# Two transformer layers: cross-attention and gated feed-forward, partly in fp8

A Trainium2 kernel in raw Bass, and a series of changes to it. Each change is traced through the code, then its result is given.

The kernel runs two layers over 16 row tiles of 128 rows. Layer 0 attention is a software-pipelined loop over tiles, its feed-forward runs over four groups of four tiles, layer 1 attention runs over eight tile pairs with eight steps each, and a last feed-forward runs over groups again. The sync queue loads weights and context, the tensor engine multiplies into PSUM banks, and Scalar, Vector and Pool split, normalise and evacuate. SBUF is laid out as a stack: a closed `ExitStack` gives its columns to later buffers, so the order of the `sb` calls decides which buffers share bytes. Counting semaphores order the engines, the DMAs and the reuse of shared bytes.

## The inputs

The reference program's inputs, by name, type and shape:

~~~text
x: float32 [32, 64, 256]
ctx_1024: float32 [32, 64, 128]
L0_xattn_Wq: float32 [256, 256]
L0_xattn_bq: float32 [256]
L0_xattn_Wk: float32 [128, 256]
L0_xattn_bk: float32 [256]
L0_xattn_Wv: float32 [128, 256]
L0_xattn_bv: float32 [256]
L0_xattn_Wkv_dca: float32 [128, 512]
L0_xattn_bkv_dca: float32 [512]
L0_xattn_qn_w: float32 [16]
L0_xattn_qn_b: float32 [16]
L0_xattn_kn_w: float32 [16]
L0_xattn_kn_b: float32 [16]
L0_xattn_kn_dca_w: float32 [16]
L0_xattn_kn_dca_b: float32 [16]
L0_xattn_Wo: float32 [256, 256]
L0_xattn_bo: float32 [256]
L0_ffn_gate_w: float32 [256, 768]
L0_ffn_up_w: float32 [256, 768]
L0_ffn_down_w: float32 [768, 256]
L0_ffn_gate_scale: float32 [768]
L0_ffn_up_scale: float32 [768]
L0_ffn_down_scale: float32 [256]
L1_xattn_Wq: float32 [256, 2048]
L1_xattn_Wk: float32 [128, 2048]
L1_xattn_Wv: float32 [128, 2048]
L1_xattn_Wo: float32 [2048, 256]
L1_xattn_gq: float32 [128]
L1_xattn_gk: float32 [128]
L1_ffn_w_gating: float32 [2, 256, 1024]
L1_ffn_w_linear: float32 [1024, 256]
~~~

## The kernel

This version passes the check below. Parts that the changes do not touch are left out, as marked.

~~~python
from contextlib import ExitStack
import numpy as np
import concourse.bass as bass
from concourse import mybir
F32 = mybir.dt.float32
F32R = mybir.dt.float32r
BF16 = mybir.dt.bfloat16
F8 = mybir.dt.float8e4
U32 = mybir.dt.uint32
U16 = mybir.dt.uint16
ALU = mybir.AluOpType
ACT = mybir.ActivationFunctionType
AX = mybir.AxisListType
P = 128
B, S, D, CD = 32, 64, 256, 128
ROWS = B * S
NT = ROWS // P
KD = D // P
PER = P // S
H = 16
LN_EPS = 1e-5
HD0 = D // H
DCA = 16
MAIN = S - DCA
QK_EPS = 1e-6
SCALE0 = HD0 ** -0.5
PAD = 32
GRP = P // PAD
NCH = H // GRP
I0 = 768
J0 = I0 // P
GT = 4
GR = GT * P
NG = NT // GT
DH = 128
RMS_EPS = 1e-5
SCALE1 = DH ** -0.5
HC = 4
TS = H // HC
NP = NT // 2
NS = 2 * TS
# ... lines 42 to 46 left out
W_CHUNK = 256
W0_CHUNKS = W0_COLS // W_CHUNK
W_PIECE = 1024
W_PIECES = W1_COLS // W_PIECE
NU = NP * NS
W2_CHUNKS = W2_COLS // W_CHUNK
W2_FIRST = 6
ROOTS = [(0, 0, 4), (0, 4, 4), (0, 8, 4), (0, 12, 4)] + [(phase, GT * g, GT) for phase in (1, 2, 3) for g in range(NG)]
def rooted(phase, t):
    return 1 + next(n for n, (p, t0, k) in enumerate(ROOTS) if p == phase and t0 <= t < t0 + k)
E4M3_LEAST = 2.0 ** -6
E4M3_IN_BF16 = 1.5 * 2.0 ** 4
RSQRT_MAGIC = float(0x5F3759DF)
def after(eng, sem, count):
    if isinstance(count, int) and count <= 0:
        return
    eng.wait_ge(sem, count)
def run_steps(first, last, step):
    for i in range(first, last):
        step(i, i % 2)
def run_units(step, pair):
    def one_pair(p, pp):
        for s in range(NS):
            if s == 1:
                pair(p, pp)
            step(p, NS * p + s, s, pp)
    for p in range(NP):
        one_pair(p, p % 2)
    for s in range(4):
        step(NP, NU + s, s, 0)
def run_groups(steps, step):
    for g in range(NG):
        for j in range(steps):
            step(g, j, j % 2)
def live(i, n):
    return not isinstance(i, int) or 0 <= i < n
def build(nc, A, out):
# ... lines 84 to 86 left out
    ctx_dram = ctx_rows.rearrange("(t p) d -> t p d", p=P)
    root = ExitStack()
    with root:
        def sb(stack, name, shape, dt=F32):
            return stack.enter_context(nc.sbuf_tensor(name, shape, dt))
        def sem(name):
            return root.enter_context(nc.semaphore(name))
        banks = root.enter_context(nc.psum_tensor("banks", [P, 8 * 512], F32))
        bank = [banks[:, 512 * k:512 * (k + 1)] for k in range(8)]
        z_banks = banks[:, 4 * 512:6 * 512].rearrange("p (h n) -> p h n", h=2)[:, :, 0:HC // 2 * P]
        x_sb = sb(root, "x_sb", [P, NT, D])
        ident = sb(root, "ident", [P, P])
        ones_col = sb(root, "ones_col", [P, 1])
        three_half = sb(root, "three_half", [P, 1])
        row_stats = sb(root, "row_stats", [P, NT, 2])
        row_bn = sb(root, "row_bn", [P, NT, 6])
        row_rstd = sb(root, "row_rstd", [P, NT, 1])
        row_v = sb(root, "row_v", [P, GT])
        minus_half = sb(root, "minus_half", [P, 1])
        row_eps = sb(root, "row_eps", [P, 1])
        rnd = sb(root, "rnd", [P, 2, W_CHUNK])
        gate_sc = sb(root, "gate_sc", [P, J0])
        up_sc = sb(root, "up_sc", [P, J0])
        down_sc = sb(root, "down_sc", [P, D])
        gq_gk = sb(root, "gq_gk", [P, 2])
        w2 = sb(root, "w2", [P, W2_COLS], BF16)
        w2_gu = w2[:, 0:KD * 2 * I1].rearrange("p (k s n) -> p k s n", k=KD, s=2)
        w2_down = w2[:, KD * 2 * I1:W2_COLS].rearrange("p (j n) -> p j n", j=J1)
        sr = ExitStack()
        w0_raw = sb(sr, "w0_raw", [P, W0_COLS])
        wraw = sb(sr, "wraw", [P, 2 * D + 2 * D + KD * D])
        sr.close()
        w1_hi = sb(root, "w1_hi", [P, W1_COLS], F32R)
        w1_lo = sb(root, "w1_lo", [P, W1_COLS], F32R)
        w1_q = [w[:, 0:KD * H * DH].rearrange("p (k n) -> p k n", k=KD) for w in (w1_hi, w1_lo)]
        w1_k = [w[:, KD * H * DH:W1_COLS] for w in (w1_hi, w1_lo)]
        s0 = ExitStack()
        w0 = sb(s0, "w0", [P, W0_COLS], F32R)
        w0_gu = w0[:, 0:KD * 2 * I0].rearrange("p (k s n) -> p k s n", k=KD, s=2)
        w0_down = w0[:, KD * 2 * I0:W0_COLS].rearrange("p (j n) -> p j n", j=J0)
        s0.close()
        m_lo = sb(root, "m_lo", [P, H, D], F32R)
        w2_raw = sb(root, "w2_raw", [P, 2, W_CHUNK])
        sa = ExitStack()
        wq_hi = sb(sa, "wq_hi", [P, KD, D], F32R)
        wq_lo = sb(sa, "wq_lo", [P, KD, D], F32R)
        wkv_hi = sb(sa, "wkv_hi", [P, 2, 2, D], F32R)
        wkv_lo = sb(sa, "wkv_lo", [P, 2, 2, D], F32R)
        bo_bc = sb(sa, "bo_bc", [P, D])
        bqk = sb(sa, "bqk", [P, 2, D])
        bv = sb(sa, "bv", [P, D])
        ln_w = sb(sa, "ln_w", [P, 2, HD0])
        ln_b = sb(sa, "ln_b", [P, 2, HD0])
        a_xhat = sb(sa, "a_xhat", [P, 2, D])
        a_ctx = sb(sa, "a_ctx", [P, 2, CD])
        a_xT_hi = sb(sa, "a_xT_hi", [P, 2, KD, P], F32R)
        a_xT_lo = sb(sa, "a_xT_lo", [P, 2, KD, P], F32R)
        a_cT_hi = sb(sa, "a_cT_hi", [P, 2, 2, PER, 2, S], F32R)
        a_cT_lo = sb(sa, "a_cT_lo", [P, 2, 2, PER, 2, S], F32R)
        qk_cent = sb(sa, "qk_cent", [P, 2 * H, HD0])
        qk_sq = sb(sa, "qk_sq", [P, 2 * H, HD0])
# ... lines 148 to 153 left out
        qkT = sb(sa, "qkT", [P, 2, NCH, P])
        v_blk = sb(sa, "v_blk", [P, 2, PER, H // 2, 2 * HD0])
        prob = sb(sa, "prob", [P, 2, H, S])
        smax = sb(sa, "smax", [P, 2, H])
# ... lines 158 to 160 left out
        o_rows = sb(sa, "o_rows", [P, D])
        oT = sb(sa, "oT", [P, KD, P])
        wo0 = sb(sa, "wo0", [P, KD, D])
        sa.close()
        xT_hi = sb(root, "xT_hi", [P, KD, ROWS], F32R)
        xT_lo = sb(root, "xT_lo", [P, KD, ROWS], F32R)
        sf = ExitStack()
        silu = sb(sf, "silu", [P, 2, GR])
        hid = sb(sf, "hid", [P, 2, GR])
        hid_hi = sb(sf, "hid_hi", [P, 2, GR], F32R)
        hid_lo = sb(sf, "hid_lo", [P, 2, GR], F32R)
        y_tmp = sb(sf, "y_tmp", [P, GT, D])
        above_sa = sb(sf, "above_sa", [P, 4672])
        w1_raw = sb(sf, "w1_raw", [P, W1_COLS])
        f_xhat = sb(sf, "f_xhat", [P, GT, D])
        c_xhat = sb(sf, "c_xhat", [P, GT, D])
        sf.close()
        sm = ExitStack()
        m_hi = sb(sm, "m_hi", [P, H, D], F32R)
        sv = ExitStack()
        wv_raw = w1_raw[:, 0:H * DH].rearrange("p (h n) -> p h n", h=H)
        wo_raw = w1_raw[:, H * DH:H * (DH + D)].rearrange("p (h n) -> p h n", h=H)
        above_y = sb(sv, "above_y", [P, GT, D])
        wvT = sb(sv, "wvT", [P, 4, CD])
        sv.close()
        sc = ExitStack()
        c_ctx = sb(sc, "c_ctx", [P, 2, 2, CD])
        k_ctx = sb(sc, "k_ctx", [P, 2, 2, PER, CD])
        c_ctx_hi = sb(sc, "c_ctx_hi", [P, 2, 2, PER, CD], F32R)
        c_ctx_lo = sb(sc, "c_ctx_lo", [P, 2, 2, PER, CD], F32R)
        c_cT_hi = sb(sc, "c_cT_hi", [P, 2, 2, P], F32R)
        c_cT_lo = sb(sc, "c_cT_lo", [P, 2, 2, P], F32R)
        gk_q = sb(sc, "gk_q", [P, 1])
        qT = sb(sc, "qT", [P, 2, HC, P])
        q_rows = sb(sc, "q_rows", [P, HC, DH])
        q_sq = sb(sc, "q_sq", [P, HC, DH])
        k_sq = sb(sc, "k_sq", [P, HC, DH])
        k_sc = sb(sc, "k_sc", [P, 2, HC, DH])
        kT = sb(sc, "kT", [P, 2, HC, P])
        sums = sb(sc, "sums", [P, 2, 2 * HC])
        half1 = sb(sc, "half1", [P, 2 * HC])
        rstd1 = sb(sc, "rstd1", [P, 2, 2 * HC])
        tmp1 = sb(sc, "tmp1", [P, 2 * HC])
        pr = sb(sc, "pr", [P, 2, HC, S])
        pmax = sb(sc, "pmax", [P, HC])
        psums = sb(sc, "psums", [P, HC])
        pinv = sb(sc, "pinv", [P, 2, HC])
        p_n = sb(sc, "p_n", [P, 2, HC, S])
        pT_hi = sb(sc, "pT_hi", [P, HC // 2, P], F32R)
        pT_lo = sb(sc, "pT_lo", [P, HC // 2, P], F32R)
        z_hi = sb(sc, "z_hi", [P, HC, P], F32R)
        z_lo = sb(sc, "z_lo", [P, HC, P], F32R)
        sc.close()
        sm.close()
        sd = ExitStack()
        xT8 = sb(sd, "xT8", [P, KD, ROWS], F8)
        d_xhat = sb(sd, "d_xhat", [P, 2, D])
        gate_b = sb(sd, "gate_b", [P, 2, GR], BF16)
        gelu_b = sb(sd, "gelu_b", [P, 2, GR], BF16)
        up_b = sb(sd, "up_b", [P, 2, GR], BF16)
        hid_b = sb(sd, "hid_b", [P, 2, GR], BF16)
        h_pow = sb(sd, "h_pow", [P, GR], BF16)
        h_magic_b = sb(sd, "h_magic_b", [P, GR], BF16)
        h_sum = sb(sd, "h_sum", [P, GR], BF16)
        hid8 = sb(sd, "hid8", [P, 2, GR], BF16)
        y_b = sb(sd, "y_b", [P, 2, D], BF16)
        sd.close()
        x_first, x_in, w_in, bias_in = sem("x_first"), sem("x_in"), sem("w_in"), sem("bias_in")
        consts = sem("consts")
        zeros = sem("zeros")
# ... lines 231 to 267 left out
        c_xhat_ready, cxT_done, cxT_hi, cxT_lo = sem("c_xhat_ready"), sem("cxT_done"), sem("cxT_hi"), sem("cxT_lo")
        cT_done, cT_hi, cT_lo, ctx_split = sem("cT_done"), sem("cT_hi"), sem("cT_lo"), sem("ctx_split")
        k_done, k_sq_ready, k_sum_ready, k_scaled = sem("k_done"), sem("k_sq_ready"), sem("k_sum_ready"), sem("k_scaled")
        q_done, qT_ready, q_sq_ready, q_sum_ready = sem("q_done"), sem("qT_ready"), sem("q_sq_ready"), sem("q_sum_ready")
# ... lines 272 to 287 left out
        k_bank = (bank[1], bank[7])
        block = root.enter_context(nc.Block())
        A_FIRST, A_LAST = -1, NT + 2
        GUESS_N, NEWT_N, AFF_N = 4, 12, 4
        LN_N = 1 + GUESS_N
        BIAS_DMAS = 4 + PER * (4 + 2 + 4)
        def clip_u(n):
            return min(n, NU) if isinstance(n, int) else n
        def clip(n):
            return min(n, NT) if isinstance(n, int) else n
        def newton_steps(eng, done, base, y, half, tmp, first=0, last=NEWT_N):
            for n in range(first, last, 4):
                if n:
                    eng.wait_ge(done, base + n)
                eng.tensor_tensor(tmp, y, y, ALU.mult).then_inc(done, 1)
                eng.wait_ge(done, base + n + 1)
                eng.tensor_tensor(tmp, tmp, half, ALU.mult).then_inc(done, 1)
                eng.wait_ge(done, base + n + 2)
                eng.tensor_tensor(tmp, three_half[:, :].to_broadcast(tmp.shape), tmp, ALU.subtract).then_inc(done, 1)
                eng.wait_ge(done, base + n + 3)
                eng.tensor_tensor(y, y, tmp, ALU.mult).then_inc(done, 1)
        def first_guess(eng, done, base, half, var_sum, scale, eps, y):
            eng.tensor_scalar(half, var_sum, scale * 0.5, eps * 0.5, ALU.mult, ALU.add).then_inc(done, 1)
            eng.tensor_scalar(y, var_sum, scale, eps, ALU.mult, ALU.add).then_inc(done, 1)
            eng.wait_ge(done, base + 2)
            eng.tensor_scalar(y.bitcast(U32), y.bitcast(U32), 1, None, ALU.logical_shift_right).then_inc(done, 1)
            eng.wait_ge(done, base + 3)
            eng.tensor_scalar(y.bitcast(U32), y.bitcast(U32), -1.0, RSQRT_MAGIC, ALU.mult, ALU.add).then_inc(done, 1)
        def weights_in(eng, g, j):
            u, chunks = J0 * g + j, W_PIECE // W_CHUNK
            if u % chunks == 0:
                eng.wait_ge(piece_in[u // chunks], 16)
        def e4m3_magic(eng, done, base, w, magic):
            eng.tensor_scalar(magic.bitcast(U32), w.bitcast(U32), 0x7F800000, None, ALU.bitwise_and).then_inc(done, 1)
            eng.wait_ge(done, base + 1)
            eng.tensor_scalar(magic, magic, E4M3_LEAST, 1.5 * 2.0 ** 20, ALU.max, ALU.mult).then_inc(done, 1)
        def moments(dve, phase, t0, n):
            for t in range(t0, t0 + n):
                dve.wait_ge(row_steps, NT * phase + t + 1)
                dve.bn_aggr(row_stats[:, t, :], row_bn[:, t, :]).then_inc(row_aggr, 1)
        def roots(pool, phase, t0):
            n = rooted(phase, t0)
            tiles = bass.ds(t0, GT)
            pool.wait_ge(row_aggr, NT * phase + t0 + GT)
            pool.tensor_tensor(row_v[:, :], row_stats[:, tiles, 1], row_eps[:, :].to_broadcast([P, GT]), ALU.add).then_inc(row_added, 1)
            pool.wait_ge(row_added, n)
            pool.tensor_tensor(row_rstd[:, tiles, 0], row_v[:, :], minus_half[:, :].to_broadcast([P, GT]), ALU.pow).then_inc(row_ready, 1)
        def bias(eng, dst, src):
            eng.dma_start(dst, src).then_inc(bias_in, 16)
        def bias_rows(eng, b):
            main, dca = slice(b * S, b * S + MAIN), slice(b * S + MAIN, (b + 1) * S)
            for half, name in enumerate(("L0_xattn_bk", "L0_xattn_bv")):
                both = A[name].rearrange("(h two d) -> two h d", two=2, d=HD0)
                heads = slice(half * H // 2, (half + 1) * H // 2)
                bias(eng, bqk[main, 1, :].rearrange("p (h d) -> p h d", d=HD0)[:, heads, :], both[0].partition_broadcast(MAIN))
                bias(eng, bv[main, :].rearrange("p (h d) -> p h d", d=HD0)[:, heads, :], both[1].partition_broadcast(MAIN))
            bias(eng, bqk[dca, 1, :], A["L0_xattn_bkv_dca"][0:D].partition_broadcast(DCA))
            bias(eng, bv[dca, :], A["L0_xattn_bkv_dca"][D:2 * D].partition_broadcast(DCA))
            for dst, name in ((ln_w, "w"), (ln_b, "b")):
                bias(eng, dst[main, 1, :], A["L0_xattn_kn_" + name].partition_broadcast(MAIN))
                bias(eng, dst[dca, 1, :], A["L0_xattn_kn_dca_" + name].partition_broadcast(DCA))
        @block.sync
        def _(sp):
            sp.dma_start(x_sb[:, 0:GT, :], x_dram[:, 0:GT, :]).then_inc(x_first, 16)
            sp.dma_start(wraw[:, 0:D], A["L0_xattn_Wk"]).then_inc(w_in, 16)
            sp.dma_start(wraw[:, D:2 * D], A["L0_xattn_Wv"]).then_inc(w_in, 16)
            sp.dma_start(wraw[:, 2 * D:4 * D], A["L0_xattn_Wkv_dca"]).then_inc(w_in, 16)
            sp.dma_start(wraw[:, 4 * D:6 * D].rearrange("p (k n) -> p k n", k=KD),
                         A["L0_xattn_Wq"].rearrange("(k p) n -> p k n", p=P)).then_inc(w_in, 16)
            sp.dma_start(wo0[:, :, :], A["L0_xattn_Wo"].rearrange("(k p) n -> p k n", p=P)).then_inc(w_in, 16)
            for t in range(2):
                sp.dma_start(a_ctx[:, t, :], ctx_dram[t]).then_inc(ctx_in[t], 16)
            sp.dma_start(x_sb[:, GT:NT, :], x_dram[:, GT:NT, :]).then_inc(x_in, 16)
            bias_rows(sp, 1)
            for s, name in enumerate(("L0_ffn_gate_w", "L0_ffn_up_w")):
                sp.dma_start(w0_raw[:, 0:KD * 2 * I0].rearrange("p (k s n) -> p k s n", k=KD, s=2)[:, :, s, :],
                             A[name].rearrange("(k p) n -> p k n", p=P)).then_inc(w0_in, 16)
            sp.dma_start(w0_raw[:, KD * 2 * I0:W0_COLS].rearrange("p (j n) -> p j n", j=J0),
                         A["L0_ffn_down_w"].rearrange("(j p) n -> p j n", p=P)).then_inc(w0_in, 16)
            sp.dma_start(gate_sc[:, :], A["L0_ffn_gate_scale"].rearrange("(j p) -> p j", p=P),
                         allow_slow_non_contiguous=True).then_inc(sc_in, 16)
            sp.dma_start(up_sc[:, :], A["L0_ffn_up_scale"].rearrange("(j p) -> p j", p=P),
                         allow_slow_non_contiguous=True).then_inc(sc_in, 16)
            sp.dma_start(down_sc[:, :], A["L0_ffn_down_scale"].partition_broadcast(P)).then_inc(sc_in, 16)
            def step(i, k):
                t = i + 1
                if live(t, NT) and live(t - 2, NT):
                    sp.wait_ge(xT_done, t - 1)
                    sp.dma_start(a_ctx[:, (k + 1) % 2, :], ctx_dram[t]).then_inc(ctx_in[(k + 1) % 2], 16)
            run_steps(A_FIRST, A_LAST, step)
            wide = [A["L1_xattn_Wq"][k * P:(k + 1) * P, :] for k in range(KD)] + [A["L1_xattn_Wk"]]
            for piece in range(W_PIECES):
                cols = slice(piece * W_PIECE, (piece + 1) * W_PIECE)
                half = slice(piece % 2 * W_PIECE, (piece % 2 + 1) * W_PIECE)
                sp.dma_start(w1_raw[:, cols], wide[piece // 2][:, half]).then_inc(piece_in[piece], 16)
            sp.wait_ge(w1_lo_ready, H * DH // W_CHUNK)
            sp.dma_start(wv_raw, A["L1_xattn_Wv"].rearrange("p (h n) -> p h n", h=H)).then_inc(wvo_in, 16)
            for half in range(2):
                hs = slice(half * H // 2, (half + 1) * H // 2)
                sp.wait_ge(w1_lo_ready, (H * DH + (half + 1) * H // 2 * D) // W_CHUNK)
                sp.dma_start(wo_raw[:, hs, :], A["L1_xattn_Wo"].rearrange("(h p) n -> p h n", p=P)[:, hs, :]).then_inc(wvo_in, 16)
            for n, name in enumerate(("gq", "gk")):
                sp.dma_start(gq_gk[:, n:n + 1], A["L1_xattn_" + name].rearrange("(p n) -> p n", n=1)).then_inc(g_in, 16)
            sp.wait_ge(m_lo_ready, H // 2)
            def load(p, pp):
                after(sp, cT_done, p - 1)
                after(sp, ctx_split, p - 1)
                rows = ctx_rows[p * 2 * P:(p + 1) * 2 * P, :].rearrange("(a r) d -> r a d", a=2)
                sp.dma_start(c_ctx[:, pp, :, :], rows).then_inc(c_ctx_in[pp], 16)
                keys = ctx_rows[p * 2 * P:(p + 1) * 2 * P, :].rearrange("(a b r) d -> r a b d", a=2, b=PER)
                for half in range(2):
                    sp.dma_start(k_ctx[half * S:(half + 1) * S, pp, :, :, :], keys).then_inc(k_ctx_in[pp], 16)
            gu = [A["L1_ffn_w_gating"][s][k * P:(k + 1) * P, :] for k in range(KD) for s in range(2)]
            down = A["L1_ffn_w_linear"].rearrange("(j p) n -> j p n", p=P)
            def load_w2(c):
                per = I1 // W_CHUNK
                part = gu[c // per][:, c % per * W_CHUNK:(c % per + 1) * W_CHUNK] if c < 2 * KD * per else down[c - 2 * KD * per]
                after(sp, w2_ready, c - 1)
                sp.dma_start(w2_raw[:, c % 2, :], part).then_inc(w2_in[c % 2], 16)
            load(0, 0)
            load(1, 1)
            load_w2(0)
            load_w2(1)
            load(2, 0)
            for c in range(2, W2_CHUNKS):
                p, s = divmod(W2_FIRST + 2 * c - 2, NS)
                if s == 2 and p + 2 < NP:
                    load(p + 2, p % 2)
                load_w2(c)
            for g in range(NG):
                rows = slice(GT * g, GT * (g + 1))
                sp.wait_ge(d_updated, GT * (g + 1))
                sp.dma_start(out_dram[:, rows, :], x_sb[:, rows, :]).then_inc(stored, 16)
            sp.wait_ge(stored, NG * 16)
        @block.gpsimd
        def _(pool):
            pool.memset(ident[:, :], 0.0).then_inc(consts, 1)
            pool.memset(ones_col[:, :], 1.0).then_inc(consts, 1)
            pool.memset(three_half[:, :], 1.5).then_inc(consts, 1)
            pool.memset(minus_half[:, :], -0.5).then_inc(consts, 1)
            pool.memset(row_eps[:, :], LN_EPS).then_inc(consts, 1)
            pool.wait_ge(consts, 5)
# ... lines 430 to 435 left out
            roots(pool, 0, 0)
            pool.wait_ge(bias_in, BIAS_DMAS * 16)
            pool.wait_ge(zeros, 4)
            def step(i, k):
                par, nxt = k % 2, (k + 1) % 2
                t = i + 1
                if live(t, NT):
                    pool.wait_ge(xhat_ready, t + 1)
                    pool.tensor_tensor(x_sb[:, t, :], x_sb[:, t, :], bo_bc[:, :], ALU.add).then_inc(x_biased, 1)
                t = i
                if live(t, NT):
                    pool.wait_ge(scaled, t + 1)
                    after(pool, t_done, t - 1)
                    for s in range(2):
                        heads = qk_norm[:, s * H:(s + 1) * H, :]
                        pool.tensor_tensor(heads, heads, ln_w[:, s, :].unsqueeze(1).to_broadcast([P, H, HD0]),
                                           ALU.mult).then_inc(affine, 1)
                    for s in range(2):
                        pool.wait_ge(affine, AFF_N * t + 1 + s)
                        pool.tensor_tensor(
                            qk_pad[:, par, s, :, :, 0:HD0].rearrange("p c g d -> p g c d"),
                            qk_norm[:, s * H:(s + 1) * H, :].rearrange("p (g c) d -> p g c d", g=GRP),
                            ln_b[:, s, :].unsqueeze(1).unsqueeze(1).to_broadcast([P, GRP, NCH, HD0]),
                            ALU.add).then_inc(affine, 1)
                c = i
                if live(c, W0_CHUNKS):
                    pool.wait_ge(magic_steps, 2 * c + 2)
                    cols = bass.ds(c * W_CHUNK, W_CHUNK)
                    magic = rnd[:, par, :]
                    pool.tensor_tensor(w0_raw[:, cols], w0_raw[:, cols], magic, ALU.add).then_inc(w0_steps, 1)
# ... lines 466 to 468 left out
                if live(t, NT):
                    pool.wait_ge(inv_ready, t + 1)
                    for seg, (lo, hi) in enumerate(((0, MAIN), (MAIN, S))):
                        pool.tensor_tensor(prob[:, nxt, :, lo:hi], prob[:, nxt, :, lo:hi],
                                           sinv[:, nxt, seg, :].unsqueeze(2).to_broadcast([P, H, hi - lo]), ALU.mult).then_inc(prob_ready, 1)
# ... lines 474 to 483 left out
            def step(g, j, par):
                u = J0 * g + j
                cols = bass.ds(u * W_CHUNK, W_CHUNK)
                weights_in(pool, g, j)
                pool.wait_ge(w1_hi_ready, u + 1)
                pool.tensor_tensor(w1_lo[:, cols], w1_raw[:, cols], w1_hi[:, cols].bitcast(F32), ALU.subtract).then_inc(w1_lo_ready, 1)
                pool.wait_ge(hid_hi_ready, u + 1)
                after(pool, down_done, u - 1)
                pool.tensor_tensor(hid_lo[:, par, :], hid[:, par, :], hid_hi[:, par, :].bitcast(F32), ALU.subtract).then_inc(hid_lo_ready, 1)
                if j == 3 and g > 0:
                    roots(pool, 2, GT * (g - 1))
            run_groups(J0, step)
            roots(pool, 2, NT - GT)
            def step(p, i, s, pp):
# ... lines 498 to 505 left out
                if 0 <= c < W2_CHUNKS:
                    cols = slice(c * W_CHUNK, (c + 1) * W_CHUNK)
                    if not odd:
                        pool.wait_ge(w2_magic, 2 * (c + 1))
                        pool.tensor_tensor(w2_raw[:, c % 2, :], w2_raw[:, c % 2, :], rnd[:, c % 2, :], ALU.add).then_inc(w2_added, 1)
                    else:
                        pool.wait_ge(w2_added, c + 1)
                        pool.tensor_tensor(w2[:, cols], w2_raw[:, c % 2, :], rnd[:, c % 2, :], ALU.subtract).then_inc(w2_ready, 1)
                if live(i, NU + 1):
                    pool.wait_ge(guess1, GUESS_N * (i + 1))
# ... lines 516 to 524 left out
            def pair(p, pp):
                pool.wait_ge(ctx_hi_ready, p + 1)
                pool.tensor_tensor(c_ctx_lo[:, pp, :, :, :], k_ctx[:, pp, :, :, :], c_ctx_hi[:, pp, :, :, :].bitcast(F32), ALU.subtract).then_inc(ctx_split, 1)
            run_units(step, pair)
            roots(pool, 3, NT - GT)
        @block.vector
        def _(dve):
# ... lines 532 to 536 left out
            def centre(base, views, sums):
                n = len(views)
                for view, total in zip(views, sums):
                    dve.tensor_reduce(total, view, AX.X, ALU.add).then_inc(centred, 1)
                dve.wait_ge(centred, base + n)
                dve.tensor_scalar(qk_mean[:, :], qk_mean[:, :], 1.0 / HD0, None, ALU.mult).then_inc(centred, 1)
                if n > 1:
                    dve.tensor_scalar(qk_half[:, :], qk_half[:, :], 1.0 / HD0, None, ALU.mult).then_inc(centred, 1)
                dve.wait_ge(centred, base + n + (2 if n > 1 else 1))
                for view, total in zip(views, sums):
                    dve.tensor_tensor(view, view, total.unsqueeze(2).to_broadcast(view.shape), ALU.subtract).then_inc(centred, 1)
# ... lines 548 to 561 left out
            def normalised(t, k):
                after(dve, xT_done, t - 1)
                dve.wait_ge(row_ready, rooted(0, t))
                dve.tensor_scalar(a_xhat[:, k, :], x_sb[:, t, :], row_stats[:, t, 0:1], row_rstd[:, t, :],
                                  ALU.subtract, ALU.mult).then_inc(xhat_ready, 1)
            normalised(0, 0)
            def normal(t, to, done, turned):
                phase = 1 if to is f_xhat else 2
                dve.wait_ge(row_ready, rooted(phase, t))
                after(dve, turned, (t - GT) // 2 + 1)
                dve.tensor_scalar(to[:, t % GT, :], x_sb[:, t, :], row_stats[:, t, 0:1], row_rstd[:, t, :],
                                  ALU.subtract, ALU.mult).then_inc(done, 1)
            def lo_of(n, source, hi, done):
                dve.wait_ge(hi, n + 1)
                cols = slice(2 * n * P, 2 * (n + 1) * P)
                dve.tensor_tensor(xT_lo[:, :, cols].rearrange("p k (a n) -> p a k n", a=2), source[:, :].rearrange("p (a k n) -> p a k n", a=2, k=KD),
                                  xT_hi[:, :, cols].bitcast(F32).rearrange("p k (a n) -> p a k n", a=2), ALU.subtract).then_inc(done, 1)
            def step(i, k):
# ... lines 580 to 615 left out
                if live(t, NT):
                    dve.wait_ge(exp_ready, 2 * t + 2)
                    dve.tensor_reduce(ssum[:, 0, :], prob[:, nxt, :, 0:MAIN], AX.X, ALU.add).then_inc(sum_ready, 1)
                    dve.tensor_reduce(ssum[:, 1, :], prob[:, nxt, :, MAIN:S], AX.X, ALU.add).then_inc(sum_ready, 1)
                c = i
                if live(c, W0_CHUNKS):
# ... lines 622 to 630 left out
                if live(t, NT):
                    if t == 0:
                        dve.wait_ge(bias_in, BIAS_DMAS * 16)
                        centre(3 * 2 + 2, [bqk[:, :, :].rearrange("p s (h d) -> p (s h) d", d=HD0)], [qk_mean[:, :]])
                        dve.wait_ge(centred, 3 * 2 + 2 + 3)
# ... lines 636 to 638 left out
                    dve.tensor_tensor(qk_cent[:, :, :].rearrange("p h d -> p (h d)"), bank[1][:, :],
                                      bqk[:, :, :].rearrange("p s n -> p (s n)"), ALU.add).then_inc(cent_ready, 1)
                t = i
                if live(t, NT):
                    dve.wait_ge(v_done, t + 1)
                    after(dve, o_done, t - 1)
                    for b in range(PER):
                        for odd in range(2):
# ... lines 647 to 649 left out
                            bsrc = bv[half, :].rearrange("p (r two d) -> p two r d", two=2, d=HD0)[:, odd]
                            dve.tensor_tensor(place, src, bsrc, ALU.add).then_inc(v_ready, 1)
                if live(i + 2, NT):
                    normalised(i + 2, par)
# ... lines 654 to 674 left out
                if live(t, NT):
                    dve.wait_ge(s_group, GRP * (t + 1))
                    after(dve, shifted, 4 * t)
                    for c in range(2):
                        half = bank[5 + c][:, :].rearrange("p (h s) -> p h s", s=S)
                        hh = slice(c * H // 2, (c + 1) * H // 2)
                        dve.tensor_reduce(smax[:, 0, hh], half[:, :, 0:MAIN], AX.X, ALU.max).then_inc(max_ready, 1)
                        dve.tensor_reduce(smax[:, 1, hh], half[:, :, MAIN:S], AX.X, ALU.max).then_inc(max_ready, 1)
            run_steps(A_FIRST, A_LAST, step)
            dve.wait_ge(sc_in, 3 * 16)
# ... lines 685 to 709 left out
            def group_scaled(g):
                dve.wait_ge(down_done, J0 * (g + 1))
                after(dve, f_updated, 2 * g)
                for b in range(2):
                    two = bank[4 + b][:, :].rearrange("p (r n) -> p r n", r=2)
                    dve.tensor_tensor(y_tmp[:, 2 * b:2 * b + 2, :], two, down_sc[:, :].unsqueeze(1).to_broadcast([P, 2, D]), ALU.mult).then_inc(f_scaled, 1)
            def group_output(g):
                for b in range(2):
                    rows = x_sb[:, GT * g + 2 * b:GT * g + 2 * b + 2, :]
                    dve.wait_ge(f_scaled, 2 * g + b + 1)
                    dve.tensor_tensor(rows, y_tmp[:, 2 * b:2 * b + 2, :], rows, ALU.add).then_inc(f_updated, 1)
                for b in range(2):
                    dve.wait_ge(f_updated, 2 * g + b + 1)
                    for r in range(2):
                        t = GT * g + 2 * b + r
                        dve.bn_stats(row_bn[:, t, :], x_sb[:, t, :]).then_inc(row_steps, 1)
# ... lines 726 to 743 left out
            def ctx_lo(p, pp):
                dve.wait_ge(cT_hi, p + 1)
                dve.tensor_tensor(c_cT_lo[:, pp, :, :], bank[1][:, 0:2 * P].rearrange("p (a n) -> p a n", a=2),
                                  c_cT_hi[:, pp, :, :].bitcast(F32), ALU.subtract).then_inc(cT_lo, 1)
            ctx_lo(0, 0)
            def step(p, i, s, pp):
# ... lines 750 to 797 left out
                if 0 <= c < W2_CHUNKS and not odd:
                    dve.wait_ge(w2_in[c % 2], 16 * (c // 2 + 1))
                    after(dve, w2_ready, c - 1)
                    e4m3_magic(dve, w2_magic, 2 * c, w2_raw[:, c % 2, :], rnd[:, c % 2, :])
            def output(p):
                dve.wait_ge(out_done, NS * (p + 1))
                tiles = bass.ds(2 * p, 2)
                dve.tensor_tensor(x_sb[:, tiles, :], bank[6][:, :].rearrange("p (a n) -> p a n", a=2), x_sb[:, tiles, :], ALU.add).then_inc(c_updated, 1)
                dve.wait_ge(c_updated, p + 1)
                for a in range(2):
                    dve.bn_stats(row_bn[:, 2 * p + a, :], x_sb[:, 2 * p + a, :]).then_inc(row_steps, 1)
                moments(dve, 3, 2 * p, 2)
            run_units(step, lambda p, pp: None)
            output(NP - 1)
            def transposed8(t, k):
                after(dve, dT_done, t - 1)
                dve.wait_ge(row_ready, rooted(3, t))
                dve.tensor_scalar(d_xhat[:, k, :], x_sb[:, t, :], row_stats[:, t, 0:1], row_rstd[:, t, :],
                                  ALU.subtract, ALU.mult).then_inc(d_xhat_ready, 1)
            for t in range(GT):
                transposed8(t, t % 2)
            def step(g, j, par):
                u = J1 * g + j
                if j < GT and live(g + 1, NG):
                    transposed8(GT * (g + 1) + j, j % 2)
                if live(u - 1, NG * J1):
                    hidden8(u - 1, 1 - par)
                if j == 2 and live(g - 1, NG):
                    group_output8(g - 1)
# ... lines 827 to 839 left out
            def group_output8(g):
                for b in range(2):
                    if b == 0:
                        dve.wait_ge(d_down_done, J1 * (g + 1))
                    after(dve, d_updated, GT * g + 2 * b)
                    two = bank[4 + b][:, :].rearrange("p (r n) -> p r n", r=2)
                    rows = x_sb[:, bass.ds(GT * g + 2 * b, 2), :]
                    dve.tensor_copy(y_b[:, :, :], two).then_inc(d_rounded_y, 1)
                    dve.wait_ge(d_rounded_y, 2 * g + b + 1)
                    dve.tensor_tensor(rows, y_b[:, :, :], rows, ALU.add).then_inc(d_updated, 2)
            run_groups(J1, step)
            hidden8(NG * J1 - 1, 1)
            group_output8(NG - 1)
        @block.scalar
        def _(act):
            bias(act, bo_bc[:, :], A["L0_xattn_bo"].partition_broadcast(P))
            bias(act, bqk[:, 0, :], A["L0_xattn_bq"].partition_broadcast(P))
            bias(act, ln_w[:, 0, :], A["L0_xattn_qn_w"].partition_broadcast(P))
            bias(act, ln_b[:, 0, :], A["L0_xattn_qn_b"].partition_broadcast(P))
            bias_rows(act, 0)
            act.wait_ge(centred, 3 * 2 + 2)
            main = wraw[:, 0:2 * D].rearrange("p (h two d) -> p two h d", two=2, d=HD0)
            act.activation(wkv_hi[:, :, 0, :].rearrange("p s (h d) -> p s h d", d=HD0), main, ACT.Copy).then_inc(w_hi_ready, 1)
            act.activation(wkv_hi[:, :, 1, :], wraw[:, 2 * D:4 * D].rearrange("p (s n) -> p s n", s=2), ACT.Copy).then_inc(w_hi_ready, 1)
            act.activation(wq_hi[:, :, :], wraw[:, 4 * D:6 * D].rearrange("p (k n) -> p k n", k=KD), ACT.Copy).then_inc(w_hi_ready, 1)
            act.wait_ge(zeros, 4)
            def hi_of(n, source, turned, done):
                act.wait_ge(turned, n + 1)
                cols = slice(2 * n * P, 2 * (n + 1) * P)
                act.activation(xT_hi[:, :, cols].rearrange("p k (a n) -> p a k n", a=2), source[:, :].rearrange("p (a k n) -> p a k n", a=2, k=KD), ACT.Copy).then_inc(done, 1)
            def step(i, k):
                par, nxt = k % 2, (k + 1) % 2
                t = i + 1
                if live(t, NT):
                    act.wait_ge(xT_done, t + 1)
                    after(act, v_done, t - 1)
                    act.activation(a_xT_hi[:, nxt, :, :], bank[0][:, 0:D].rearrange("p (k n) -> p k n", k=KD), ACT.Copy).then_inc(xT_hi_ready, 1)
                    keys = bank[0][:, D:D + P].rearrange("p (b s) -> p b s", b=PER)
                    for seg, (lo, hi) in enumerate(((0, MAIN), (MAIN, S))):
                        act.activation(a_cT_hi[:, nxt, seg, :, :, lo:hi],
                                       keys[:, :, lo:hi].unsqueeze(2).to_broadcast([P, PER, 2, hi - lo]), ACT.Copy).then_inc(xT_hi_ready, 1)
                t = i - 1
                if live(t, NT):
                    act.wait_ge(shifted, 4 * (t + 1))
                    for lo, hi in ((0, MAIN), (MAIN, S)):
                        act.activation(prob[:, nxt, :, lo:hi], prob[:, nxt, :, lo:hi], ACT.Exp, scale=SCALE0).then_inc(exp_ready, 1)
                t = i - 2
# ... lines 887 to 914 left out
            def hidden_hi(u, par):
                act.wait_ge(hid_ready, u + 1)
                after(act, down_done, u - 1)
                act.activation(hid_hi[:, par, :], hid[:, par, :], ACT.Copy).then_inc(hid_hi_ready, 1)
            def step(g, j, par):
# ... lines 920 to 929 left out
                weights_in(act, g, j)
                cols = bass.ds(u * W_CHUNK, W_CHUNK)
                act.activation(w1_hi[:, cols], w1_raw[:, cols], ACT.Copy).then_inc(w1_hi_ready, 1)
            run_groups(J0, step)
# ... lines 934 to 943 left out
            def ctx_hi(p, pp):
                act.wait_ge(cT_done, p + 1)
                act.activation(c_cT_hi[:, pp, :, :].rearrange("p a n -> p (a n)"), bank[1][:, 0:2 * P], ACT.Copy).then_inc(cT_hi, 1)
            ctx_hi(0, 0)
# ... lines 948 to 985 left out
            def pair(p, pp):
                act.wait_ge(k_ctx_in[pp], 16 * (p - pp) + 32)
                act.activation(c_ctx_hi[:, pp, :, :, :], k_ctx[:, pp, :, :, :], ACT.Copy).then_inc(ctx_hi_ready, 1)
            run_units(step, pair)
            def transposed_evac(t, k):
                act.wait_ge(dT_done, t + 1)
                act.activation(xT8[:, :, bass.ds(t * P, P)], bank[6 + k][:, 0:D].rearrange("p (k n) -> p k n", k=KD), ACT.Copy, saturate=False).then_inc(dT_ready, 1)
            for t in range(GT):
                transposed_evac(t, t % 2)
            def step(g, j, par):
                u = J1 * g + j
                act.wait_ge(d_gate_done, u + 1)
                after(act, gelu_ready, u - 1)
                act.activation(gate_b[:, par, :], bank[par][:, :], ACT.Copy).then_inc(gate_b_ready, 1)
                act.wait_ge(d_up_done, u + 1)
                after(act, hid_b_ready, u - 1)
                act.activation(up_b[:, par, :], bank[2 + par][:, :], ACT.Copy).then_inc(up_b_ready, 1)
                if live(u - 1, NG * J1):
                    gelu(u - 1, 1 - par)
                if 1 <= j <= GT and live(g + 1, NG):
                    transposed_evac(GT * (g + 1) + j - 1, (j - 1) % 2)
            def gelu(u, par):
                act.wait_ge(gate_b_ready, u + 1)
                after(act, hid_b_ready, u - 1)
                act.activation(gelu_b[:, par, :], gate_b[:, par, :], ACT.Gelu_apprx_tanh).then_inc(gelu_ready, 1)
            run_groups(J1, step)
            gelu(NG * J1 - 1, 1)
        def three(out_, w, v, start, stop, last_of=None):
            (wh, wl), (vh, vl) = w, v
            nc.tensor.matmul(out_, wh, vh, start=start, stop=False)
            nc.tensor.matmul(out_, wh, vl, start=False, stop=False)
            return nc.tensor.matmul(out_, wl, vh, start=False, stop=stop)
        def each_once(cT):
            return cT.rearrange("p b c s -> p (b c s)")[:, S:3 * S]
        @block.tensor
        def _(pe):
# ... lines 1022 to 1024 left out
            def turned(n, to, source, ready, done, free):
                pe.wait_ge(ready, 2 * n + 2)
                if free is not None:
                    pe.wait_ge(*free)
                for a in range(2):
                    for kk in range(KD):
                        last = nc.tensor.transpose(to[:, (a * KD + kk) * P:(a * KD + kk + 1) * P], source[:, (2 * n + a) % GT, kk * P:(kk + 1) * P], ident[:, :])
                last.then_inc(done, 1)
# ... lines 1033 to 1178 left out
            def ctx_T(p, pp):
                pe.wait_ge(c_ctx_in[pp], 8 * (p - pp) + 16)
                for a in range(2):
                    last = nc.tensor.transpose(bank[1][:, a * P:(a + 1) * P], c_ctx[:, pp, a, :], ident[:, :])
                last.then_inc(cT_done, 1)
            ctx_T(0, 0)
            def step(p, i, s, pp):
# ... lines 1186 to 1188 left out
                if live(i, NU):
                    if s == 0:
                        pe.wait_ge(cT_lo, p + 1)
                    if s == 6:
                        pe.wait_ge(cT_lo, min(p + 2, NP))
                    after(pe, k_scaled, i - 1)
                    cols = slice(g * HC * DH, (g + 1) * HC * DH)
# ... lines 1196 to 1198 left out
                if live(u, NU):
                    zp = 1 - pp if s < 4 else pp
                    pe.wait_ge(pT_lo_ready, u + 1)
                    if s == 4:
                        pe.wait_ge(ctx_split, p + 1)
                    after(pe, z_lo_ready, u)
                    for b in range(PER):
# ... lines 1206 to 1270 left out
            def transposed8(t, k):
                pe.wait_ge(d_xhat_ready, t + 1)
                after(pe, dT_ready, t - 1)
                for kk in range(KD):
                    last = nc.tensor.transpose(bank[6 + k][:, kk * P:(kk + 1) * P], d_xhat[:, k, kk * P:(kk + 1) * P], ident[:, :])
                last.then_inc(dT_done, 1)
            for t in range(GT):
                transposed8(t, t % 2)
            def down8(g, j, par):
                u = J1 * g + j
                pe.wait_ge(hid8_ready, u + 1)
                if j == 0:
                    after(pe, d_updated, GT * g)
                for r in range(GT):
                    last = nc.tensor.matmul(bank[4 + r // 2][:, (r % 2) * D:(r % 2 + 1) * D],
                                            hid8[:, par, r * P:(r + 1) * P], w2_down[:, j, :],
                                            start=j == 0 and r % 2 == 0, stop=j == J1 - 1, skip_group_check=True)
                last.then_inc(d_down_done, 1)
# ... lines 1289 to 1308 left out
INPUTS = ["x", "ctx_1024"] + ["L0_xattn_" + n for n in (
# ... lines 1310 to 1313 left out
def kernel(**inputs):
# ... lines 1315 to 1318 left out
    for name in INPUTS:
        a = np.ascontiguousarray(inputs[name])
        arrays["in_" + name] = a
        dram[name] = nc.dram_tensor("in_" + name, a.shape, mybir.dt.from_np(a.dtype), kind="ExternalInput").ap()
    out = nc.dram_tensor("out_x", (B, S, D), F32, kind="ExternalOutput").ap()
# ... lines 1324 to 1327 left out
~~~

## The check

Each version is built for the chip and then run in the instruction-level simulator with its race detector on. The run must end, and the outputs must be finite and agree with the reference within bounds. A version can fail by a data race (a PSUM bank conflict among them), a semaphore race, a deadlock, NaN or inf, wrong values, a read of memory that it has not written, or a refusal by the build. The simulator fills memory that was never written with NaN and refuses most reads of bytes that still belong to an earlier tile.

## Change 1, to the kernel above

~~~diff
--- before.py
+++ after.py
@@ -126,7 +126,7 @@
         w0_down = w0[:, KD * 2 * I0:W0_COLS].rearrange("p (j n) -> p j n", j=J0)
         s0.close()
         m_lo = sb(root, "m_lo", [P, H, D], F32R)
-        w2_raw = sb(root, "w2_raw", [P, 2, W_CHUNK])
+        c_xhat = sb(root, "c_xhat", [P, GT, D])
         sa = ExitStack()
         wq_hi = sb(sa, "wq_hi", [P, KD, D], F32R)
         wq_lo = sb(sa, "wq_lo", [P, KD, D], F32R)
@@ -173,14 +173,12 @@
         above_sa = sb(sf, "above_sa", [P, 4672])
         w1_raw = sb(sf, "w1_raw", [P, W1_COLS])
         f_xhat = sb(sf, "f_xhat", [P, GT, D])
-        c_xhat = sb(sf, "c_xhat", [P, GT, D])
         sf.close()
         sm = ExitStack()
         m_hi = sb(sm, "m_hi", [P, H, D], F32R)
         sv = ExitStack()
         wv_raw = w1_raw[:, 0:H * DH].rearrange("p (h n) -> p h n", h=H)
         wo_raw = w1_raw[:, H * DH:H * (DH + D)].rearrange("p (h n) -> p h n", h=H)
-        above_y = sb(sv, "above_y", [P, GT, D])
         wvT = sb(sv, "wvT", [P, 4, CD])
         sv.close()
         sc = ExitStack()
@@ -210,6 +208,7 @@
         pT_lo = sb(sc, "pT_lo", [P, HC // 2, P], F32R)
         z_hi = sb(sc, "z_hi", [P, HC, P], F32R)
         z_lo = sb(sc, "z_lo", [P, HC, P], F32R)
+        w2_raw = sb(sc, "w2_raw", [P, 2, W_CHUNK])
         sc.close()
         sm.close()
         sd = ExitStack()
@@ -332,20 +331,6 @@
             pool.tensor_tensor(row_v[:, :], row_stats[:, tiles, 1], row_eps[:, :].to_broadcast([P, GT]), ALU.add).then_inc(row_added, 1)
             pool.wait_ge(row_added, n)
             pool.tensor_tensor(row_rstd[:, tiles, 0], row_v[:, :], minus_half[:, :].to_broadcast([P, GT]), ALU.pow).then_inc(row_ready, 1)
-        def bias(eng, dst, src):
-            eng.dma_start(dst, src).then_inc(bias_in, 16)
-        def bias_rows(eng, b):
-            main, dca = slice(b * S, b * S + MAIN), slice(b * S + MAIN, (b + 1) * S)
-            for half, name in enumerate(("L0_xattn_bk", "L0_xattn_bv")):
-                both = A[name].rearrange("(h two d) -> two h d", two=2, d=HD0)
-                heads = slice(half * H // 2, (half + 1) * H // 2)
-                bias(eng, bqk[main, 1, :].rearrange("p (h d) -> p h d", d=HD0)[:, heads, :], both[0].partition_broadcast(MAIN))
-                bias(eng, bv[main, :].rearrange("p (h d) -> p h d", d=HD0)[:, heads, :], both[1].partition_broadcast(MAIN))
-            bias(eng, bqk[dca, 1, :], A["L0_xattn_bkv_dca"][0:D].partition_broadcast(DCA))
-            bias(eng, bv[dca, :], A["L0_xattn_bkv_dca"][D:2 * D].partition_broadcast(DCA))
-            for dst, name in ((ln_w, "w"), (ln_b, "b")):
-                bias(eng, dst[main, 1, :], A["L0_xattn_kn_" + name].partition_broadcast(MAIN))
-                bias(eng, dst[dca, 1, :], A["L0_xattn_kn_dca_" + name].partition_broadcast(DCA))
         @block.sync
         def _(sp):
             sp.dma_start(x_sb[:, 0:GT, :], x_dram[:, 0:GT, :]).then_inc(x_first, 16)
@@ -358,7 +343,29 @@
             for t in range(2):
                 sp.dma_start(a_ctx[:, t, :], ctx_dram[t]).then_inc(ctx_in[t], 16)
             sp.dma_start(x_sb[:, GT:NT, :], x_dram[:, GT:NT, :]).then_inc(x_in, 16)
-            bias_rows(sp, 1)
+            n = 0
+            def bias(dst, src):
+                nonlocal n
+                sp.dma_start(dst, src).then_inc(bias_in, 16)
+                n += 1
+            bias(bo_bc[:, :], A["L0_xattn_bo"].partition_broadcast(P))
+            bias(bqk[:, 0, :], A["L0_xattn_bq"].partition_broadcast(P))
+            bias(ln_w[:, 0, :], A["L0_xattn_qn_w"].partition_broadcast(P))
+            bias(ln_b[:, 0, :], A["L0_xattn_qn_b"].partition_broadcast(P))
+            for b in range(PER):
+                main, dca = slice(b * S, b * S + MAIN), slice(b * S + MAIN, (b + 1) * S)
+                for half, name in enumerate(("L0_xattn_bk", "L0_xattn_bv")):
+                    both = A[name].rearrange("(h two d) -> two h d", two=2, d=HD0)
+                    heads = slice(half * H // 2, (half + 1) * H // 2)
+                    bias(bqk[main, 1, :].rearrange("p (h d) -> p h d", d=HD0)[:, heads, :],
+                         both[0].partition_broadcast(MAIN))
+                    bias(bv[main, :].rearrange("p (h d) -> p h d", d=HD0)[:, heads, :],
+                         both[1].partition_broadcast(MAIN))
+                bias(bqk[dca, 1, :], A["L0_xattn_bkv_dca"][0:D].partition_broadcast(DCA))
+                bias(bv[dca, :], A["L0_xattn_bkv_dca"][D:2 * D].partition_broadcast(DCA))
+                for dst, name in ((ln_w, "w"), (ln_b, "b")):
+                    bias(dst[main, 1, :], A["L0_xattn_kn_" + name].partition_broadcast(MAIN))
+                    bias(dst[dca, 1, :], A["L0_xattn_kn_dca_" + name].partition_broadcast(DCA))
             for s, name in enumerate(("L0_ffn_gate_w", "L0_ffn_up_w")):
                 sp.dma_start(w0_raw[:, 0:KD * 2 * I0].rearrange("p (k s n) -> p k s n", k=KD, s=2)[:, :, s, :],
                              A[name].rearrange("(k p) n -> p k n", p=P)).then_inc(w0_in, 16)
@@ -390,8 +397,6 @@
                 sp.dma_start(gq_gk[:, n:n + 1], A["L1_xattn_" + name].rearrange("(p n) -> p n", n=1)).then_inc(g_in, 16)
             sp.wait_ge(m_lo_ready, H // 2)
             def load(p, pp):
-                after(sp, cT_done, p - 1)
-                after(sp, ctx_split, p - 1)
                 rows = ctx_rows[p * 2 * P:(p + 1) * 2 * P, :].rearrange("(a r) d -> r a d", a=2)
                 sp.dma_start(c_ctx[:, pp, :, :], rows).then_inc(c_ctx_in[pp], 16)
                 keys = ctx_rows[p * 2 * P:(p + 1) * 2 * P, :].rearrange("(a b r) d -> r a b d", a=2, b=PER)
@@ -408,10 +413,11 @@
             load(1, 1)
             load_w2(0)
             load_w2(1)
-            load(2, 0)
             for c in range(2, W2_CHUNKS):
                 p, s = divmod(W2_FIRST + 2 * c - 2, NS)
-                if s == 2 and p + 2 < NP:
+                if s == 6 and p + 2 < NP:
+                    sp.wait_ge(cT_done, p + 1)
+                    sp.wait_ge(ctx_split, p + 1)
                     load(p + 2, p % 2)
                 load_w2(c)
             for g in range(NG):
@@ -852,11 +858,6 @@
             group_output8(NG - 1)
         @block.scalar
         def _(act):
-            bias(act, bo_bc[:, :], A["L0_xattn_bo"].partition_broadcast(P))
-            bias(act, bqk[:, 0, :], A["L0_xattn_bq"].partition_broadcast(P))
-            bias(act, ln_w[:, 0, :], A["L0_xattn_qn_w"].partition_broadcast(P))
-            bias(act, ln_b[:, 0, :], A["L0_xattn_qn_b"].partition_broadcast(P))
-            bias_rows(act, 0)
             act.wait_ge(centred, 3 * 2 + 2)
             main = wraw[:, 0:2 * D].rearrange("p (h two d) -> p two h d", two=2, d=HD0)
             act.activation(wkv_hi[:, :, 0, :].rearrange("p s (h d) -> p s h d", d=HD0), main, ACT.Copy).then_inc(w_hi_ready, 1)
~~~

The change moves c_xhat below sa and w2_raw into sc, drops above_y, issues every bias DMA from the sync queue, and alters when load runs and where its waits stand. Two things are to be checked: whether every read of w0 bytes that c_xhat shares comes before c_xhat is written, and whether load is called for each pair whose c_ctx_in count ctx_T awaits.

`m_lo` has H * D = 4096 columns and starts where `w0` started; `w0` has KD * 2 * I0 + J0 * D = 4608. `c_xhat` comes next with 1024 columns, so it covers `w0` columns 4096 to 4607, blocks j = 4 and 5 of `w0_down`. Its writer `normal` has two waits. For tile 0 in phase 2, `row_ready` must reach rooted(2, 0) = 9, which the Pool posts at `if j == 3 and g > 0:` in group 1; the `turned` count is -1 and is skipped. Neither counts `down_done`. The Pool issues `hid_lo` for j = 4 of group 1 only after that root, so blocks 4 and 5 are still to be read in groups 1 to 3. Those reads of `w0` meet bytes of `c_xhat`.

`s == 6` needs c = 1, 5, 9 and so on, and the loop starts at 2, so load(2, 0) never happens. `ctx_T` for pair 2 awaits `c_ctx_in[0]` at 32 and finds 16, while the next load into slot 0, at c = 9, stands behind `cT_done` at 3: a deadlock. These loads stand behind `m_lo_ready`, and `m_lo` lies on `w0`, so the first fault is met first.

Verdict: it reads memory that it has not written, or goes out of bounds.

Result: the version read memory that it had not written, or went out of bounds.

~~~text
RuntimeError: Attempt to read data for sbuf tensor w0 (id: 26) accessed memory that's potentially conflicting with
  - c_xhat (line 91, 
~~~

## Change 2, to the kernel above

~~~diff
--- before.py
+++ after.py
@@ -126,7 +126,6 @@
         w0_down = w0[:, KD * 2 * I0:W0_COLS].rearrange("p (j n) -> p j n", j=J0)
         s0.close()
         m_lo = sb(root, "m_lo", [P, H, D], F32R)
-        w2_raw = sb(root, "w2_raw", [P, 2, W_CHUNK])
         sa = ExitStack()
         wq_hi = sb(sa, "wq_hi", [P, KD, D], F32R)
         wq_lo = sb(sa, "wq_lo", [P, KD, D], F32R)
@@ -180,7 +179,6 @@
         sv = ExitStack()
         wv_raw = w1_raw[:, 0:H * DH].rearrange("p (h n) -> p h n", h=H)
         wo_raw = w1_raw[:, H * DH:H * (DH + D)].rearrange("p (h n) -> p h n", h=H)
-        above_y = sb(sv, "above_y", [P, GT, D])
         wvT = sb(sv, "wvT", [P, 4, CD])
         sv.close()
         sc = ExitStack()
@@ -210,6 +208,7 @@
         pT_lo = sb(sc, "pT_lo", [P, HC // 2, P], F32R)
         z_hi = sb(sc, "z_hi", [P, HC, P], F32R)
         z_lo = sb(sc, "z_lo", [P, HC, P], F32R)
+        w2_raw = sb(sc, "w2_raw", [P, 2, W_CHUNK])
         sc.close()
         sm.close()
         sd = ExitStack()
@@ -332,20 +331,6 @@
             pool.tensor_tensor(row_v[:, :], row_stats[:, tiles, 1], row_eps[:, :].to_broadcast([P, GT]), ALU.add).then_inc(row_added, 1)
             pool.wait_ge(row_added, n)
             pool.tensor_tensor(row_rstd[:, tiles, 0], row_v[:, :], minus_half[:, :].to_broadcast([P, GT]), ALU.pow).then_inc(row_ready, 1)
-        def bias(eng, dst, src):
-            eng.dma_start(dst, src).then_inc(bias_in, 16)
-        def bias_rows(eng, b):
-            main, dca = slice(b * S, b * S + MAIN), slice(b * S + MAIN, (b + 1) * S)
-            for half, name in enumerate(("L0_xattn_bk", "L0_xattn_bv")):
-                both = A[name].rearrange("(h two d) -> two h d", two=2, d=HD0)
-                heads = slice(half * H // 2, (half + 1) * H // 2)
-                bias(eng, bqk[main, 1, :].rearrange("p (h d) -> p h d", d=HD0)[:, heads, :], both[0].partition_broadcast(MAIN))
-                bias(eng, bv[main, :].rearrange("p (h d) -> p h d", d=HD0)[:, heads, :], both[1].partition_broadcast(MAIN))
-            bias(eng, bqk[dca, 1, :], A["L0_xattn_bkv_dca"][0:D].partition_broadcast(DCA))
-            bias(eng, bv[dca, :], A["L0_xattn_bkv_dca"][D:2 * D].partition_broadcast(DCA))
-            for dst, name in ((ln_w, "w"), (ln_b, "b")):
-                bias(eng, dst[main, 1, :], A["L0_xattn_kn_" + name].partition_broadcast(MAIN))
-                bias(eng, dst[dca, 1, :], A["L0_xattn_kn_dca_" + name].partition_broadcast(DCA))
         @block.sync
         def _(sp):
             sp.dma_start(x_sb[:, 0:GT, :], x_dram[:, 0:GT, :]).then_inc(x_first, 16)
@@ -358,7 +343,29 @@
             for t in range(2):
                 sp.dma_start(a_ctx[:, t, :], ctx_dram[t]).then_inc(ctx_in[t], 16)
             sp.dma_start(x_sb[:, GT:NT, :], x_dram[:, GT:NT, :]).then_inc(x_in, 16)
-            bias_rows(sp, 1)
+            n = 0
+            def bias(dst, src):
+                nonlocal n
+                sp.dma_start(dst, src).then_inc(bias_in, 16)
+                n += 1
+            bias(bo_bc[:, :], A["L0_xattn_bo"].partition_broadcast(P))
+            bias(bqk[:, 0, :], A["L0_xattn_bq"].partition_broadcast(P))
+            bias(ln_w[:, 0, :], A["L0_xattn_qn_w"].partition_broadcast(P))
+            bias(ln_b[:, 0, :], A["L0_xattn_qn_b"].partition_broadcast(P))
+            for b in range(PER):
+                main, dca = slice(b * S, b * S + MAIN), slice(b * S + MAIN, (b + 1) * S)
+                for half, name in enumerate(("L0_xattn_bk", "L0_xattn_bv")):
+                    both = A[name].rearrange("(h two d) -> two h d", two=2, d=HD0)
+                    heads = slice(half * H // 2, (half + 1) * H // 2)
+                    bias(bqk[main, 1, :].rearrange("p (h d) -> p h d", d=HD0)[:, heads, :],
+                         both[0].partition_broadcast(MAIN))
+                    bias(bv[main, :].rearrange("p (h d) -> p h d", d=HD0)[:, heads, :],
+                         both[1].partition_broadcast(MAIN))
+                bias(bqk[dca, 1, :], A["L0_xattn_bkv_dca"][0:D].partition_broadcast(DCA))
+                bias(bv[dca, :], A["L0_xattn_bkv_dca"][D:2 * D].partition_broadcast(DCA))
+                for dst, name in ((ln_w, "w"), (ln_b, "b")):
+                    bias(dst[main, 1, :], A["L0_xattn_kn_" + name].partition_broadcast(MAIN))
+                    bias(dst[dca, 1, :], A["L0_xattn_kn_dca_" + name].partition_broadcast(DCA))
             for s, name in enumerate(("L0_ffn_gate_w", "L0_ffn_up_w")):
                 sp.dma_start(w0_raw[:, 0:KD * 2 * I0].rearrange("p (k s n) -> p k s n", k=KD, s=2)[:, :, s, :],
                              A[name].rearrange("(k p) n -> p k n", p=P)).then_inc(w0_in, 16)
@@ -390,8 +397,6 @@
                 sp.dma_start(gq_gk[:, n:n + 1], A["L1_xattn_" + name].rearrange("(p n) -> p n", n=1)).then_inc(g_in, 16)
             sp.wait_ge(m_lo_ready, H // 2)
             def load(p, pp):
-                after(sp, cT_done, p - 1)
-                after(sp, ctx_split, p - 1)
                 rows = ctx_rows[p * 2 * P:(p + 1) * 2 * P, :].rearrange("(a r) d -> r a d", a=2)
                 sp.dma_start(c_ctx[:, pp, :, :], rows).then_inc(c_ctx_in[pp], 16)
                 keys = ctx_rows[p * 2 * P:(p + 1) * 2 * P, :].rearrange("(a b r) d -> r a b d", a=2, b=PER)
@@ -408,10 +413,11 @@
             load(1, 1)
             load_w2(0)
             load_w2(1)
-            load(2, 0)
             for c in range(2, W2_CHUNKS):
                 p, s = divmod(W2_FIRST + 2 * c - 2, NS)
-                if s == 2 and p + 2 < NP:
+                if s == 6 and p + 2 < NP:
+                    sp.wait_ge(cT_done, p + 1)
+                    sp.wait_ge(ctx_split, p + 1)
                     load(p + 2, p % 2)
                 load_w2(c)
             for g in range(NG):
@@ -852,11 +858,6 @@
             group_output8(NG - 1)
         @block.scalar
         def _(act):
-            bias(act, bo_bc[:, :], A["L0_xattn_bo"].partition_broadcast(P))
-            bias(act, bqk[:, 0, :], A["L0_xattn_bq"].partition_broadcast(P))
-            bias(act, ln_w[:, 0, :], A["L0_xattn_qn_w"].partition_broadcast(P))
-            bias(act, ln_b[:, 0, :], A["L0_xattn_qn_b"].partition_broadcast(P))
-            bias_rows(act, 0)
             act.wait_ge(centred, 3 * 2 + 2)
             main = wraw[:, 0:2 * D].rearrange("p (h two d) -> p two h d", two=2, d=HD0)
             act.activation(wkv_hi[:, :, 0, :].rearrange("p s (h d) -> p s h d", d=HD0), main, ACT.Copy).then_inc(w_hi_ready, 1)
~~~

The change moves w2_raw from root into sc, drops above_y, issues every bias DMA from the sync queue, and alters when load runs and waits. Two things are to be checked: whether w0 stays clear of wq_hi and xT_hi while their contents are needed, and whether load fills c_ctx and k_ctx for every pair before that pair's readers wait on it.

`w0` has 3072 + 1536 = 4608 columns, and `m_lo` reuses only its first 4096. Without `w2_raw` behind `m_lo`, `sa` starts at `w0` column 4096. `wq_hi` (512 columns) and, after `sa.close()`, `xT_hi[:, 0, 0:512]` then cover `w0` columns 4096 to 4607. These are chunks 16 and 17 of `W0_CHUNKS` = 18, handled at i = 16 and 17, and blocks j = 4 and 5 of `w0_down`. Those weights must survive until `down_done` reaches 24, while `xT_hi` holds tiles 0 to 3, which `lo_of` reads back for n = 0 and 1. Both are live through group 0 on one set of bytes. Written second, `xT_hi` destroys the weights; written first, its reads meet bytes that belong to `w0`.

`s == 6` needs c = 1, 5, 9 and so on, but the loop starts at 2, so load(2, 0) is missing. `ctx_T` for pair 2 awaits `c_ctx_in[0]` >= 32 and finds 16; the next load into slot 0, at c = 9, stands behind `cT_done` >= 3 from that transpose. This deadlock comes later, because the loads follow `m_lo_ready` and `m_lo` itself lies on `w0`.

Verdict: it reads memory that it has not written, or goes out of bounds.

Result: the version read memory that it had not written, or went out of bounds.

~~~text
RuntimeError: Attempt to read data for sbuf tensor xT_hi (id: 61) accessed memory that's potentially conflicting with
  - w0 (line 91, 
~~~

## Change 3, to the kernel above

~~~diff
--- before.py
+++ after.py
@@ -358,7 +358,29 @@
             for t in range(2):
                 sp.dma_start(a_ctx[:, t, :], ctx_dram[t]).then_inc(ctx_in[t], 16)
             sp.dma_start(x_sb[:, GT:NT, :], x_dram[:, GT:NT, :]).then_inc(x_in, 16)
-            bias_rows(sp, 1)
+            n = 0
+            def bias(dst, src):
+                nonlocal n
+                sp.dma_start(dst, src).then_inc(bias_in, 16)
+                n += 1
+            bias(bo_bc[:, :], A["L0_xattn_bo"].partition_broadcast(P))
+            bias(bqk[:, 0, :], A["L0_xattn_bq"].partition_broadcast(P))
+            bias(ln_w[:, 0, :], A["L0_xattn_qn_w"].partition_broadcast(P))
+            bias(ln_b[:, 0, :], A["L0_xattn_qn_b"].partition_broadcast(P))
+            for b in range(PER):
+                main, dca = slice(b * S, b * S + MAIN), slice(b * S + MAIN, (b + 1) * S)
+                for half, name in enumerate(("L0_xattn_bk", "L0_xattn_bv")):
+                    both = A[name].rearrange("(h two d) -> two h d", two=2, d=HD0)
+                    heads = slice(half * H // 2, (half + 1) * H // 2)
+                    bias(bqk[main, 1, :].rearrange("p (h d) -> p h d", d=HD0)[:, heads, :],
+                         both[0].partition_broadcast(MAIN))
+                    bias(bv[main, :].rearrange("p (h d) -> p h d", d=HD0)[:, heads, :],
+                         both[1].partition_broadcast(MAIN))
+                bias(bqk[dca, 1, :], A["L0_xattn_bkv_dca"][0:D].partition_broadcast(DCA))
+                bias(bv[dca, :], A["L0_xattn_bkv_dca"][D:2 * D].partition_broadcast(DCA))
+                for dst, name in ((ln_w, "w"), (ln_b, "b")):
+                    bias(dst[main, 1, :], A["L0_xattn_kn_" + name].partition_broadcast(MAIN))
+                    bias(dst[dca, 1, :], A["L0_xattn_kn_dca_" + name].partition_broadcast(DCA))
             for s, name in enumerate(("L0_ffn_gate_w", "L0_ffn_up_w")):
                 sp.dma_start(w0_raw[:, 0:KD * 2 * I0].rearrange("p (k s n) -> p k s n", k=KD, s=2)[:, :, s, :],
                              A[name].rearrange("(k p) n -> p k n", p=P)).then_inc(w0_in, 16)
~~~

The change makes the sync queue issue the full set of bias loads through a local bias function, while the scalar queue keeps issuing its own bias loads. Two things are to be checked: whether bias_in reaching BIAS_DMAS * 16 means that every bias DMA has landed, and whether no bytes of bo_bc, bqk, bv, ln_w or ln_b are written by two unordered DMAs.

`BIAS_DMAS` is 4 + 2 * 10 = 24, so `pool.wait_ge(bias_in, BIAS_DMAS * 16)` and its Vector twin wait for 384. SP now issues 4 + 20 = 24 bias DMAs. Scalar still issues its four plus the ten of `bias_rows(act, 0)`. All 38 raise `bias_in`, up to 608. Scalar's 14 and SP's first 10 already make 384, with SP's ten DMAs for b = 1, the only ones that fill partitions 64 to 127 of the key and value biases, still outstanding. The count does not mean that every load has landed.

`bias(act, bo_bc[:, :], ...)` is the first instruction on Scalar, and SP's `bias(bo_bc[:, :], ...)` has only DMA starts before it. Neither waits. The Trainium skill's page "DMA: Bandwidth & Descriptors" lets only a waited completion semaphore order two DMAs. So `bo_bc` has two unordered writers, and this is met before any wait on `bias_in`. Both copy the same source, so on a chip the double write alone would leave the right bytes; the early count would not protect its readers.

Verdict: it fails with a data race.

Result: the version failed with a data race.

~~~text
RaceCondition: Single-core race (core 0)
WRITE(bo_bc) without proper synchronization with prior op WRITE(bo_bc) that updates bias_in to 16, but this WRITE only waited on bias_in >= 0. Both are SDMA packets (numbered per (queue, engine) ring, over the whole run, in the order their producers registered them): prior is packets on HWDGE queue of Activation (qActDynamicHW) engines 0,1,2,3,4,5,6,7,8,9,10,11,12,13,14,15 (#0 on engine 0); current is packets on HWDGE queue of SP (qSPDynamicHW) engines 0,1,2,3,4,5,6,7,8,9,10,11,12,13,14,15 (#9 on engine 0): different DMA queues, and nothing but a waited semaphore orders packets across queues.  [cut]
[cut]
~~~
